# A change to a kernel

A Trainium2 kernel in raw Bass. Each change is traced through the code before it is run; then its result is given, and at the end why.

## The inputs

From the reference program:

~~~python
kernel_name = 'mk_gnn_resnorm_d2_gnn_r8_a703b8'
~~~

The reference program's inputs, by name, type and shape:

~~~text
x: float32 [6250, 160]
src: int32 [200000]
dst: int32 [200000]
edge_attr_16: float32 [200000, 16]
edge_attr_32: float32 [200000, 32]
edge_attr_4: float32 [200000, 4]
node_vec1: float32 [6250, 1]
L0_gnn_W1: float32 [64, 8, 64]
L0_gnn_W2: float32 [32, 8, 64]
L0_gnn_W3: float32 [64, 8, 32]
L0_gnn_W4: float32 [32, 8, 32]
L0_gnn_Wm: float32 [160, 160]
L0_gnn_bm: float32 [160]
L0_gnn_Wu: float32 [320, 160]
L0_gnn_bu: float32 [160]
L1_gnn_Wfc1: float32 [16, 64]
L1_gnn_Wfc2: float32 [64, 192]
L1_gnn_Wsc0: float32 [64, 64]
L1_gnn_Wsc1: float32 [32, 32]
L1_gnn_Wl1_0: float32 [64, 64]
L1_gnn_Wl1_1: float32 [32, 32]
L1_gnn_Wl2_s: float32 [96, 64]
L1_gnn_Wl2_v: float32 [96, 32]
L1_gnn_Wa: float32 [96, 1]
~~~

## The kernel

This version passes the check below. Parts that the changes do not touch are left out, as marked.

~~~python
import concourse.bass as bass
from concourse import mybir
from contextlib import ExitStack
import numpy as np
fp32 = mybir.dt.float32
bf16 = mybir.dt.bfloat16
i32 = mybir.dt.int32
ALU = mybir.AluOpType
ACT = mybir.ActivationFunctionType
AX = mybir.AxisListType
P = 128
N_NODES = 6250
# ... lines 13 to 41 left out
QUAD = 4
QUADS = TILES // QUAD
QUAD_EDGES = QUAD * P
# ... lines 45 to 66 left out
    def sem(n):
        return nc.alloc_semaphore(name=f"{stage}{g.name}_{n}")
# ... lines 69 to 372 left out
def rank_constants(groupings):
    k = np.arange(P)
    gp, hi = k // 32, k % 32
    out = {
# ... lines 377 to 379 left out
        "own_group": np.repeat(gp[:, None] == np.arange(4)[None, :], LO, axis=1).astype(np.float32),
# ... lines 381 to 388 left out
    out["in_last"] = (k[:, None] < (N_EDGES - LAST_QUAD * QUAD_EDGES) // QUAD).astype(np.float32)
    out["tile_slot"] = (QUAD * np.arange(NODES_OUT) % SLOTS_E).astype(np.int32).reshape(1, NODES_OUT)
# ... lines 391 to 399 left out
class Scatter:
    def __init__(self, ctx, nc, s_begun, name, width):
# ... lines 402 to 406 left out
        self.s_begun = s_begun
# ... lines 408 to 418 left out
def scatter_records(nc, pool, S, n_parts, src, dst, R, out):
    def chunk(t, r, first):
# ... lines 421 to 424 left out
        pool.sem_inc(S.s_begun, 1)
# ... lines 426 to 431 left out
        pool.sem_inc(S.s_begun, 1)
        for j in range(CHUNK):
            nc.gpsimd.indirect_dma_start(out=out, out_offset=bass.IndirectOffsetOnAxis(ap=S.place[:, r, j:j + 1], axis=0),
                                         in_=S.stage[:, r, j, :], in_offset=None).then_inc(S.s_out[r], 16)
# ... lines 436 to 442 left out
def load_rank_constants(nc, ctx, sem, A, ident, ident16, iota, first, stage=""):
# ... lines 444 to 474 left out
def gnn_kernel(nc, A, out, scratch):
    D0 = 160
    NS, NV = 64, 32
    VG = 4
# ... lines 479 to 488 left out
    with outer:
# ... lines 490 to 499 left out
        s_begun = sem_in(outer)("begun")
# ... lines 501 to 511 left out
        src_q = sb("src_q", [P, QUADS, QUAD])
        dst_q = sb("dst_q", [P, QUADS, QUAD], bf16)
# ... lines 514 to 518 left out
        with nc.cleanup_on_exit(), ExitStack() as ctx:
            sb, ps = sb_in(ctx), ps_in(ctx)
            def sem(n):
                return nc.alloc_semaphore(name=n)
# ... lines 523 to 532 left out
            with ExitStack() as pro:
# ... lines 534 to 552 left out
                before = sb("before", [P, P])
# ... lines 554 to 580 left out
                with nc.Block() as block:
# ... lines 582 to 600 left out
                    def _(dve):
# ... lines 602 to 642 left out
                        nc.vector.tensor_copy(first_q[:, :], first_f[:, :, :].rearrange("o n (a v) -> o (n a) v", v=QUAD)[:, :, 0])
# ... lines 644 to 784 left out
            with ExitStack() as main:
# ... lines 786 to 820 left out
                spare = [by_node[0:1, r, :, :].rearrange("o c w -> o (c w)")[:, QUAD * QUAD_EDGES:] for r in range(2)]
# ... lines 822 to 837 left out
                with nc.Block() as block:
# ... lines 839 to 875 left out
                    def _(pool):
                        nc.gpsimd.memset(by_node[:, :, :, :], 0.0).then_inc(s_set, 16)
                        nc.gpsimd.memset(stage[:, :, :, :], 1.0).then_inc(s_set, 16)
                        def scatter(t, r, first=False):
                            n = t * 2 + r
                            if not first:
                                pool.wait_ge(s_out[r], t * (16 * EP))
                                pool.sem_inc(s_begun, 1)
                            pool.wait_ge(s_place, n + 1)
                            pool.wait_ge(s_loc, n + 1)
                            for g in range(PAIRS0):
                                pool.wait_ge(s_mev, n * PAIRS0 + (BANKS + g + 1))
                                pool.sem_inc(s_begun, 1)
                                for k in (2 * g, 2 * g + 1):
                                    nc.gpsimd.indirect_dma_start(out=msgs, out_offset=bass.IndirectOffsetOnAxis(ap=place[:, r, k:k + 1], axis=0),
                                                                 in_=stage[:, r, k, :], in_offset=None).then_inc(s_out[r], 16)
# ... lines 892 to 900 left out
                    def _(dve):
# ... lines 902 to 909 left out
                        def places(t, at, key, fresh, s, lo, hi):
                            def find(i):
                                if i >= 2:
                                    dve.wait_ge(s_took, t * UNITS + (i - 1))
                                elif at is not None:
# ... lines 915 to 917 left out
                            def count(i):
# ... lines 919 to 922 left out
                                elif at is not None:
# ... lines 924 to 926 left out
                            def take(i):
                                dve.wait_ge(s_run, t * UNITS + (i + 1))
                                dve.sem_inc(s_begun, 1)
# ... lines 930 to 932 left out
                            if fresh and lo == 0:
# ... lines 934 to 938 left out
                                else:
                                    dve.wait_ge(s_fresh, s + 1)
                                    dve.sem_inc(s_begun, 1)
# ... lines 942 to 947 left out
                            if hi == UNITS:
                                dve.wait_ge(s_took, t * UNITS + UNITS)
                                dve.sem_inc(s_begun, 1)
# ... lines 951 to 981 left out
                        def quad_tables():
# ... lines 983 to 1005 left out
                            every = 2 * QUAD
# ... lines 1007 to 1047 left out
                    def _(act):
# ... lines 1049 to 1115 left out
                        for c, table in enumerate((src_q, dst_q)):
                            for b in range(QB + 1):
                                rows = P if b < QB else QR
                                act.wait_ge(s_quad_ps, c * (QB + 1) + b + 1)
                                nc.scalar.copy(table[:, b * P:b * P + rows, :].rearrange("p j v -> p v j"),
                                               ps_m[b][:, :].rearrange("p (v j) -> p v j", v=QUAD)[:, :, 0:rows]).then_inc(s_tabs, 1)
                    @block.tensor
                    def _(pe):
# ... lines 1124 to 1177 left out
                        pe.sem_inc(s_mev, BANKS)
                        pe.sem_inc(s_msg, PAIRS0)
# ... lines 1180 to 1194 left out
                        for c in range(2):
                            flat = by_node[:, c, :, :].rearrange("p c w -> p (c w)")[:, 0:4 * QUAD_EDGES].rearrange("p (b e) -> p b e", e=QUAD_EDGES)
                            for b in range(QB + 1):
# ... lines 1198 to 1201 left out
                                for v in range(QUAD):
                                    last = nc.tensor.transpose(ps_m[b][:, v * P:v * P + rows], flat[0:rows, b, :].rearrange("p (e v) -> p v e", v=QUAD)[:, v, :],
# ... lines 1204 to 1210 left out
        with nc.cleanup_on_exit(), ExitStack() as ctx:
            sb, ps = sb_in(ctx), ps_in(ctx)
            def sem(n):
                return nc.alloc_semaphore(name=n)
# ... lines 1215 to 1225 left out
            with nc.Block() as block:
# ... lines 1227 to 1257 left out
                def _(dve):
# ... lines 1259 to 1271 left out
                    dve.sem_inc(s_add, BANKSZ)
# ... lines 1273 to 1281 left out
                    dve.sem_inc(s_clear, 1)
# ... lines 1283 to 1289 left out
                def _(pe):
# ... lines 1291 to 1298 left out
                    pe.sem_inc(s_sum, RINGZ)
# ... lines 1300 to 1312 left out
        with nc.cleanup_on_exit(), ExitStack() as ctx:
            sb, ps = sb_in(ctx, "any_"), ps_in(ctx, "any_")
            def sem(n):
                return nc.alloc_semaphore(name="any_" + n)
# ... lines 1317 to 1319 left out
            S1 = Scatter(ctx, nc, s_begun, "edges1", REC1)
            parts0 = [(A["edge_attr_32"], 0)]
            parts1 = [(A["edge_attr_16"], 0), (A["edge_attr_4"], 16)]
            S0 = Scatter(ctx, nc, s_begun, "edges0", REC0)
# ... lines 1324 to 1357 left out
        with nc.cleanup_on_exit(), ExitStack() as ctx:
            sb, ps = sb_in(ctx, "z_"), ps_in(ctx, "z_")
            def sem(n):
                return nc.alloc_semaphore(name="z_" + n)
            RING = 2 * GPB0
# ... lines 1363 to 1376 left out
            rec = sb("rec", [P, RING, VG, REC0])
            xg = sb("xg", [P, RING, VG, D0])
# ... lines 1379 to 1392 left out
            s_rec = [sem(f"rec{r}") for r in range(RING // 2)]
            s_xg = [sem(f"xg{r}") for r in range(RING // 2)]
# ... lines 1395 to 1404 left out
            FREE = {"z": RING, "za": 2, "zb": 2, "o_ps": 2, "o": 1, "win": 1, "acc": 2}
            def load_records(engine, visits, t, i):
                n = t * RING + i
                engine.wait_ge(s_z, n + 1)
                engine.sem_inc(s_begun, 1)
# ... lines 1410 to 1412 left out
            with nc.Block() as block:
                @block.sync
                def _(sp):
                    with sp.If(edges_out_of_order(sp) > 0):
# ... lines 1417 to 1422 left out
                        for i in range(RING // 2):
# ... lines 1424 to 1438 left out
                        for i in range(RING // 2, RING):
                            load_records(sp, range(0, VG - 1), 0, i)
                        with sp.Fori(1, ROUNDS0) as t:
                            with sp.If(t < rounds):
                                for i in range(RING):
                                    load_records(sp, range(0, VG - 1), t, i)
                        sp.sem_inc(s_begun, 1)
                @block.gpsimd
                def _(pool):
                    with pool.If(edges_out_of_order(pool) > 0):
# ... lines 1449 to 1451 left out
                        def group(t, i):
                            n = t * RING + i
                            pool.wait_ge(s_z, n + 1)
                            pool.wait_ge(s_rec[i // 2], (t + 1) * HALF)
                            pool.sem_inc(s_begun, 1)
                            for v in range(VG):
                                nc.gpsimd.indirect_dma_start(out=xg[:, i, v, :], out_offset=None, in_=A["x"],
                                                             in_offset=bass.IndirectOffsetOnAxis(ap=rec[:, i, v, REC0 - 1:REC0].bitcast(i32), axis=0)).then_inc(s_xg[i // 2], 16)
                        with pool.Fori(0, ROUNDS0) as t:
                            with pool.If(t < rounds):
                                for i in range(RING):
                                    group(t, i)
                        pool.sem_inc(s_begun, 1)
                @block.vector
                def _(dve):
                    with dve.If(edges_out_of_order(dve) > 0):
# ... lines 1468 to 1485 left out
                        def products(t, h, g):
                            i, k = h * GPB0 + g, t * 2 + h
                            n = t * RING + i
# ... lines 1489 to 1497 left out
                            dve.wait_ge(s_z, n + (RING - 1))
# ... lines 1499 to 1538 left out
                        dve.sem_inc(s_begun, 1)
                @block.scalar
                def _(act):
                    with act.If(edges_out_of_order(act) > 0):
                        rounds = rounds_of(act, 0)
                        def evacuate(t, h, g):
                            i, k = h * GPB0 + g, t * 2 + h
                            n = t * RING + i
                            if g == 0:
                                act.wait_ge(s_o_ps, k + 1)
                            act.wait_ge(s_z, n + (RING + 1))
# ... lines 1550 to 1564 left out
                        for i in range(RING):
# ... lines 1566 to 1576 left out
                        act.sem_inc(s_begun, 1)
                @block.tensor
                def _(pe):
                    with pe.If(edges_out_of_order(pe) > 0):
                        rounds = rounds_of(pe, 0)
                        def sums(t, h, g):
                            i = h * GPB0 + g
                            n = t * RING + i
# ... lines 1585 to 1639 left out
                        pe.sem_inc(s_begun, 1)
# ... lines 1641 to 1843 left out
                        if not first:
                            pe.wait_ge(s_x1t, j - 1)
                        pe.wait_ge(s_x1, j + 1)
                        nc.tensor.transpose(ps_t[r][:, 0:P], x1[:, r, 0:P], ident[:, :])
                        nc.tensor.transpose(ps_t[r][:, P:2 * P], x1[:, r, NV:D0], ident[:, :]).then_inc(s_t, 1)
                    def products(j, r, first):
                        if not first:
                            pe.wait_ge(s_fo, j - 1)
                            pe.wait_ge(s_bo, j - 1)
                        pe.wait_ge(s_x1t, j + 1)
                        for bank, c in ((ps_f[r], 0), (ps_s[r], D0)):
                            nc.tensor.matmul(bank[:, 0:D0], x1t[:, r, 0, :], wn_a[:, c:c + D0], start=True, stop=False)
                            last = nc.tensor.matmul(bank[:, 0:D0], x1t[:, r, 1, :], wn_b[:, c:c + D0], start=False, stop=True)
                        last.then_inc(s_f, 1)
                    update(0, 0, True)
                    update(0, 1, True)
                    transposes(0, 0, True)
                    update(1, 0, False)
                    transposes(1, 1, True)
                    products(0, 0, True)
                    update(1, 1, False)
                    transposes(2, 0, False)
                    products(1, 1, True)
                    with pe.Fori(2, NODE_TILES // 2) as t:
                        update(t, 0, False)
                        transposes(t * 2 - 1, 1, False)
                        products(t * 2 - 2, 0, False)
                        update(t, 1, False)
                        transposes(t * 2, 0, False)
                        products(t * 2 - 1, 1, False)
                    transposes(NODE_TILES - 1, 1, False)
                    products(NODE_TILES - 2, 0, False)
                    products(NODE_TILES - 1, 1, False)
        acc_ctx.close()
        with ExitStack() as ctx:
            sb, ps, sem = sb_in(ctx, "q_"), ps_in(ctx, "q_"), sem_in(ctx, "q_")
            AHEAD, BATCH = 4, 2 * QUAD
            RING = 2 * AHEAD
            PAIRS = BATCH // 2
            BATCHES = TILES // BATCH
            ROUNDS = BATCHES // AHEAD
            CX, CY, CZ, C0, CB0, CBZ = range(6)
            OUT = D0 + 2
            MORE = P - NV - 1
            wfc1 = sb("wfc1", [P, 2, P])
            wfc2 = sb("wfc2", [P, 192])
            wl2 = sb("wl2", [P, 6, OUT])
            factor2 = sb("factor2", [P, 6])
            in_last = sb("in_last", [P, 1])
            tile_slot = sb("tile_slot", [1, NODES_OUT], i32)
            counted = sb("counted", [P, 3], bf16)
            zero = sb("zero", [P, 1])
            a16 = sb("a16", [P, AHEAD, 2, QUAD * 16])
            a4 = sb("a4", [P, AHEAD, 2, QUAD * 4])
            index = sb("index", [P, AHEAD, BATCH], i32)
            fg = sb("fg", [P, RING, QUAD, D0])
            onehot = sb("onehot", [P, AHEAD, BATCH, 32], bf16)
            onehot_sh = sb("onehot_sh", [P, AHEAD, BATCH, 4, 32])
            scal_t = sb("scal_t", [P, 2, P])
            hot_sum = sb("hot_sum", [P, AHEAD, 2, 32], bf16)
            hidden = sb("hidden", [P, 2, PAIRS, P])
            prod = sb("prod", [P, 2, BATCH, 2, D0])
            sums = sb("sums", [P, SLOTS_E + 1, W1_])
            full = sb("full", [P, 4, W1_])
            ta = sb("ta", [P, 4, 4, 32])
            tb = sb("tb", [P, 2, 4, 32])
            base = sb("base", [P, D0])
            made = sb("made", [P, OUT])
            gate = sb("gate", [P, 4])
            y = sb("y", [P, D0])
            stats = sb("stats", [P, 6])
            mean_var = sb("mean_var", [P, 2])
            std = sb("std", [P, 1])
            rstd = sb("rstd", [P, 1])
            x2 = sb("x2", [P, D0])
            ps_h = ps("ps_h", [P, 2, 512])
            ps_w = ps("ps_w", [P, 2, 2, 2, 256])
            ps_m = ps("ps_m", [P, 512])
            ps_a = ps("ps_a", [P, 512])
            s_zero, s_w, s_prep, s_scaled, s_cnt, s_clean = (sem(n) for n in ("zero", "w", "prep", "scaled", "cnt", "clean"))
            s_harm, s_numbers = sem("harm"), sem("numbers")
            s_a16 = [sem(f"a16_{h}") for h in range(AHEAD)]
            s_a4 = [sem(f"a4_{h}") for h in range(AHEAD)]
            s_fg = [sem(f"fg{i}") for i in range(RING)]
            s_index, s_hot, s_hsum, s_oh = sem("index"), sem("hot"), sem("hsum"), sem("oh")
            s_scal_t, s_h, s_hid, s_wt = (sem(n) for n in ("scal_t", "h", "hid", "wt"))
            s_msg, s_m, s_add = sem("msg"), sem("m"), sem("add")
            s_full, s_clear, s_ft, s_fc, s_fo, s_fr = (sem(n) for n in ("full", "clear", "ft", "fc", "fo", "fr"))
            s_gate, s_y, s_bn, s_var, s_std, s_rstd, s_x2 = (sem(n) for n in ("gate", "y", "bn", "var", "std", "rstd", "x2"))
            s_base, s_out = sem("base"), sem("out")
            WEIGHTS = 16 * (10 + 15 + 3)
            numbers, harmonics = ps_a[:, 0:32], ps_a[:, 32:32 + 4 * BATCH]
            def place_of(v):
                return v % 2 * 2 + v // 2
            def reached(engine, semaphore, value):
                if not isinstance(value, int) or value > 0:
                    engine.wait_ge(semaphore, value)
            with nc.Block() as block:
                @block.sync
                def _(sp):
                    of16 = A["edge_attr_16"].rearrange("p t w -> (p t) w").rearrange("(j p v) w -> p j (v w)", p=P, v=QUAD)
                    of4 = A["edge_attr_4"].rearrange("p t w -> (p t) w").rearrange("(j p v) w -> p j (v w)", p=P, v=QUAD)
                    def load_scalars(t, h):
                        k = t * AHEAD + h
                        reached(sp, s_scal_t, k - AHEAD + 1)
                        sp.dma_start(a16[:, h, :, :], of16[:, bass.ds(k * 2, 2), :]).then_inc(s_a16[h], 16)
                    def load_harmonics(t, h):
                        k = t * AHEAD + h
                        reached(sp, s_oh, k - AHEAD + 1)
                        sp.dma_start(a4[:, h, :, :], of4[:, bass.ds(k * 2, 2), :]).then_inc(s_a4[h], 16)
                    def load_base(i):
                        reached(sp, s_y, i)
                        sp.dma_start(base[:, :], base_tab[bass.ds(i * P, P), :]).then_inc(s_base, 16)
                    def store(i):
                        sp.wait_ge(s_x2, i + 1)
                        sp.dma_start(out[bass.ds(i * P, P), :], x2[:, :]).then_inc(s_out, 16)
                    for h in range(AHEAD):
                        load_scalars(0, h)
                        load_harmonics(0, h)
                    sp.wait_ge(s_zero, 2)
                    for v in range(BATCH):
                        sp.dma_start(wfc1[16 * v:16 * v + 16, v // 2 % 2, v % 2 * 64:v % 2 * 64 + 64], A["Wfc1"]).then_inc(s_w, 16)
                    for v in range(2):
                        sp.dma_start(wfc2[64 * v:64 * v + 64, :], A["Wfc2"]).then_inc(s_w, 16)
                    sp.dma_start(in_last[:, :], A["in_last"]).then_inc(s_w, 16)
                    sp.dma_start(tile_slot[:, :], A["tile_slot"]).then_inc(s_w, 16)
                    S_, V_, A_ = A["Wl2_s"], A["Wl2_v"], A["Wa"]
                    al = D0
                    pieces = [(wl2[0:64, C0, 0:64], S_[0:64, :]), (wl2[0:64, C0, al:al + 1], A_[0:64, :]),
                              (wl2[64:96, C0, 64:96], V_[64:96, :]), (wl2[96:128, C0, 96:128], V_[64:96, :]),
                              (wl2[0:64, CX, 64:96], V_[0:64, :]), (wl2[64:96, CX, 0:64], S_[64:96, :]), (wl2[64:96, CX, al:al + 1], A_[64:96, :]),
                              (wl2[0:64, CY, 96:128], V_[0:64, :]), (wl2[96:128, CY, 0:64], S_[64:96, :]), (wl2[96:128, CY, al:al + 1], A_[64:96, :]),
                              (wl2[0:64, CZ, 128:160], V_[0:64, :]),
                              (wl2[MORE:MORE + NV, CB0, 128:160], V_[64:96, :]), (wl2[P - 1:P, CB0, al + 1:al + 2], A["ident"][0:1, 0:1]),
                              (wl2[MORE:MORE + NV, CBZ, 0:64], S_[64:96, :]), (wl2[MORE:MORE + NV, CBZ, al:al + 1], A_[64:96, :]),
                              (factor2[:, :], A["factor2"])]
                    for tile, dram in pieces:
                        sp.dma_start(tile, dram).then_inc(s_w, 16)
                    def iteration(t, tile=None, stored=None, ahead=True):
                        for h in range(AHEAD):
                            if ahead:
                                load_scalars(t + 1, h)
                                load_harmonics(t + 1, h)
                            if h == 2 and stored is not None:
                                store(stored)
                            if h == 2 and tile is not None:
                                load_base(tile)
                    iteration(0)
                    iteration(1)
                    iteration(2, 0)
                    with sp.Fori(3, ROUNDS - 1) as t:
                        iteration(t, t - DONE_LAG, t - DONE_LAG - 1)
                    iteration(ROUNDS - 1, ROUNDS - 3, ROUNDS - 4, ahead=False)
                    for i in (ROUNDS - 2, ROUNDS - 1):
                        load_base(i)
                        store(i - 1)
                    store(ROUNDS - 1)
                    sp.wait_ge(s_out, 16 * NODES_OUT)
                @block.gpsimd
                def _(pool):
                    def gather(t, i):
                        n = t * RING + i
                        reached(pool, s_msg, n - RING + 1)
                        if i % 2 == 0:
# ... lines 2008 to 2013 stand in the diff
                        gather(0, i)
                    with pool.Fori(1, ROUNDS) as t:
                        for i in range(RING):
                            gather(t, i)
                @block.vector
                def _(dve):
                    nc.vector.memset(wfc1[:, :, :], 0.0).then_inc(s_zero, 1)
                    nc.vector.memset(wl2[:, :, :], 0.0).then_inc(s_zero, 1)
                    nc.vector.memset(sums[:, :, :], 0.0).then_inc(s_prep, 1)
                    nc.vector.memset(counted[:, 0:1], 1.0).then_inc(s_prep, 1)
                    nc.vector.memset(counted[:, 2:3], 0.0).then_inc(s_prep, 1)
                    nc.vector.memset(zero[:, :], 0.0).then_inc(s_prep, 1)
                    nc.vector.memset(ps_m[:, :], 0.0).then_inc(s_clean, 1)
                    def onehots(t, h):
                        k = t * AHEAD + h
                        reached(dve, s_m, (k - AHEAD + 1) * 2)
                        dve.sem_inc(s_begun, 1)
                        oh = onehot[:, h, :, :]
                        nc.vector.tensor_tensor(oh, numbers.unsqueeze(1).broadcast_to([P, BATCH, 32]),
                                                dst_q[:, bass.ds(k * 2, 2), :].rearrange("p j v -> p (j v)").unsqueeze(2).broadcast_to([P, BATCH, 32]),
                                                ALU.is_equal).then_inc(s_hot, 1)
                        dve.wait_ge(s_hot, k + 1)
                        with nc.allow_low_precision("sums of four zeros and ones are exact"):
                            nc.vector.tensor_reduce(hot_sum[:, h, :, :], oh.rearrange("p (g v) m -> p g m v", v=QUAD), AX.X, ALU.add).then_inc(s_hsum, 1)
                        dve.wait_ge(s_a4[h], (t + 1) * 16)
                        reached(dve, s_oh, k)
                        nc.vector.tensor_copy(harmonics, a4[:, h, :, :].rearrange("p g w -> p (g w)")).then_inc(s_harm, 1)
                        dve.wait_ge(s_harm, k + 1)
                        nc.vector.tensor_tensor(onehot_sh[:, h, :, :, :], oh.unsqueeze(2).broadcast_to([P, BATCH, 4, 32]),
                                                harmonics.rearrange("p (v c) -> p v c", c=4).unsqueeze(3).broadcast_to([P, BATCH, 4, 32]),
                                                ALU.mult).then_inc(s_oh, 1)
                    def scalars(t, h):
                        k = t * AHEAD + h
                        reached(dve, s_h, k - 1)
                        dve.wait_ge(s_a16[h], (t + 1) * 16)
                        nc.vector.transpose(scal_t[:, h % 2, :], a16[:, h, :, :].rearrange("p g w -> p (g w)")).then_inc(s_scal_t, 1)
                    def message(t, h, g):
                        i, k = h * 2 + g, t * AHEAD + h
                        reached(dve, s_m, (k - 2) * 2 + g + 1)
                        dve.wait_ge(s_fg[i], (t + 1) * (16 * QUAD))
                        dve.wait_ge(s_wt, k * 2 + g + 1)
                        w = ps_w[:, g, :, :, :].rearrange("p v b w -> p (v b) w")
                        at = slice(g * QUAD, (g + 1) * QUAD)
                        for part, c in enumerate((0, 64)):
                            nc.vector.tensor_tensor(prod[:, h % 2, at, part, 0:NS], w[:, :, c:c + NS], fg[:, i, :, 0:NS], ALU.mult)
                        for part, c in enumerate((128, 160)):
                            last = nc.vector.tensor_tensor(prod[:, h % 2, at, part, NS:D0].rearrange("p v (i u) -> p v i u", u=NV),
                                                           w[:, :, c:c + NV].unsqueeze(2).broadcast_to([P, QUAD, 3, NV]),
                                                           fg[:, i, :, NS:D0].rearrange("p v (i u) -> p v i u", u=NV), ALU.mult)
                        last.then_inc(s_msg, 1)
                    def add(j):
                        slots = [dve.value_load(slot_q[0:1, c, bass.ds(j, 1)], min_val=0, max_val=SLOTS_E) for c in range(2)]
                        dve.wait_ge(s_m, j + 1)
                        dve.sem_inc(s_begun, 1)
                        for c in range(2):
                            reached(dve, s_add, j * 2 + c)
                            if c == 0:
                                dve.sem_inc(s_begun, 1)
                            at = sums[:, bass.ds(slots[c], 1), :].rearrange("p o w -> p (o w)")
                            nc.vector.scalar_tensor_tensor(at, ps_m[:, 0:W1_], split_q[:, c, bass.ds(j, 1)], at, ALU.mult, ALU.add).then_inc(s_add, 1)
                    def clear(i):
                        slot = dve.value_load(tile_slot[0:1, bass.ds(i, 1)], min_val=0, max_val=SLOTS_E - 4)
                        dve.wait_ge(s_full, i + 1)
                        dve.sem_inc(s_begun, 1)
                        nc.vector.tensor_copy(sums[:, bass.ds(slot, 4), :].rearrange("p b w -> p (b w)"), zero[:, :].broadcast_to([P, 4 * W1_])).then_inc(s_clear, 1)
                        dve.wait_ge(s_clear, i + 1)
                    def finish(i):
                        dve.wait_ge(s_fr, i + 1)
                        nc.vector.tensor_scalar(gate[:, 0:1], made[:, D0 + 1:D0 + 2], 1.0, None, ALU.max).then_inc(s_gate, 1)
                        dve.wait_ge(s_gate, i * 4 + 1)
                        nc.vector.reciprocal(gate[:, 1:2], gate[:, 0:1]).then_inc(s_gate, 1)
                        dve.wait_ge(s_gate, i * 4 + 2)
                        nc.vector.tensor_scalar(gate[:, 2:3], gate[:, 1:2], vec[:, bass.ds(i, 1)], None, ALU.mult).then_inc(s_gate, 1)
                        dve.wait_ge(s_gate, i * 4 + 3)
                        nc.vector.tensor_scalar(gate[:, 3:4], made[:, D0:D0 + 1], gate[:, 2:3], gate[:, 2:3], ALU.mult, ALU.mult).then_inc(s_gate, 1)
                        dve.wait_ge(s_gate, i * 4 + 4)
                        dve.wait_ge(s_base, (i + 1) * 16)
                        nc.vector.scalar_tensor_tensor(y[:, :], made[:, 0:D0], gate[:, 3:4], base[:, :], ALU.mult, ALU.add).then_inc(s_y, 1)
                        dve.wait_ge(s_y, i + 1)
                        nc.vector.bn_stats(stats[:, :], y[:, :]).then_inc(s_bn, 1)
                        dve.wait_ge(s_w, WEIGHTS)
                        dve.wait_ge(s_bn, i + 1)
                        nc.vector.bn_aggr(mean_var[:, :], stats[:, :]).then_inc(s_var, 1)
                    def normalise(i):
                        dve.wait_ge(s_std, i + 1)
                        nc.vector.reciprocal(rstd[:, :], std[:, :]).then_inc(s_rstd, 1)
                        reached(dve, s_out, i * 16)
                        dve.wait_ge(s_rstd, i + 1)
                        nc.vector.tensor_scalar(x2[:, :], y[:, :], mean_var[:, 0:1], rstd[:, :], ALU.subtract, ALU.mult).then_inc(s_x2, 1)
                    def iteration(t, tile=None, before=None, last=False):
                        for h in range(AHEAD):
                            k = t * AHEAD + h
                            if not (last and h >= AHEAD - 2):
                                scalars(t + (h + 2) // AHEAD, (h + 2) % AHEAD)
                            message(t, h, 0)
                            if not (isinstance(k, int) and k == 0):
                                add(k * 2 - 1)
                            message(t, h, 1)
                            add(k * 2)
                            if not (last and h == AHEAD - 1):
                                onehots(t + (h + 1) // AHEAD, (h + 1) % AHEAD)
                            if h == 1 and tile is not None:
                                clear(tile)
                            if h == 1 and before is not None:
                                normalise(before)
                            if h == 3 and tile is not None:
                                finish(tile)
                    nc.vector.tensor_copy(numbers, iota[:, 0:32]).then_inc(s_numbers, 1)
                    scalars(0, 0)
                    scalars(0, 1)
                    dve.wait_ge(s_numbers, 1)
                    onehots(0, 0)
                    dve.wait_ge(s_w, WEIGHTS)
                    nc.vector.tensor_tensor(wl2[:, :, :], wl2[:, :, :], factor2[:, :].unsqueeze(2).broadcast_to([P, 6, OUT]), ALU.mult).then_inc(s_scaled, 1)
                    nc.vector.tensor_copy(counted[:, 1:2], in_last[:, :]).then_inc(s_cnt, 1)
                    dve.wait_ge(s_prep, 4)
                    iteration(0)
                    iteration(1)
                    iteration(2, 0)
                    with dve.Fori(3, ROUNDS - 1) as t:
                        iteration(t, t - DONE_LAG, t - DONE_LAG - 1)
                    iteration(ROUNDS - 1, ROUNDS - 3, ROUNDS - 4, last=True)
                    add(2 * BATCHES - 1)
                    normalise(ROUNDS - 3)
                    for i in (ROUNDS - 2, ROUNDS - 1):
                        finish(i)
                        normalise(i)
                @block.scalar
                def _(act):
                    def silu(k, par):
                        reached(act, s_wt, (k - 1) * 2)
                        act.wait_ge(s_h, k + 1)
                        for b in range(2):
                            last = nc.scalar.activation(hidden[:, par, :, b * 64:b * 64 + 64].rearrange("p b (a e) -> p b a e", a=2),
                                                        ps_h[:, b, 0:2 * P].rearrange("p (a b e) -> p b a e", a=2, b=PAIRS), ACT.Silu, scale=0.25)
                        last.then_inc(s_hid, 1)
                    def indices(t, h):
                        k = t * AHEAD + h
                        for i in (2 * h, 2 * h + 1):
                            reached(act, s_fg[i], t * (16 * QUAD))
                        act.sem_inc(s_begun, 1)
                        nc.scalar.copy(index[:, h, :], src_q[:, bass.ds(k * 2, 2), :].rearrange("p j v -> p (j v)")).then_inc(s_index, 1)
                    def take(i, added):
                        slot = act.value_load(tile_slot[0:1, bass.ds(i, 1)], min_val=0, max_val=SLOTS_E - 4)
                        act.wait_ge(s_add, added)
                        reached(act, s_ft, i * 2)
                        act.sem_inc(s_begun, 1)
                        nc.scalar.copy(full[:, :, :], sums[:, bass.ds(slot, 4), :]).then_inc(s_full, 1)
                    def features(i, half):
                        reached(act, s_fo, i)
                        act.wait_ge(s_ft, i * 2 + half + 1)
                        for b, (tile, c) in enumerate(((ta, 4), (tb, 2))):
                            nc.scalar.copy(tile[:, :, 2 * half:2 * half + 2, :],
                                           ps_h[:, b, 256:256 + 64 * c].rearrange("p (q c n) -> p c q n", q=2, c=c)).then_inc(s_fc, 1)
                    def result(i):
                        reached(act, s_y, i)
                        act.wait_ge(s_fo, i + 1)
                        nc.scalar.copy(made[:, :], ps_h[:, 0, 256:256 + OUT]).then_inc(s_fr, 1)
                    def deviation(i):
                        act.wait_ge(s_var, i + 1)
                        nc.scalar.activation(std[:, :], mean_var[:, 1:2], ACT.Sqrt, bias=eps[:, :]).then_inc(s_std, 1)
                    def iteration(t, tile=None, before=None, last=False):
                        for h in range(AHEAD):
                            k = t * AHEAD + h
                            if tile is not None:
                                if h == 0:
                                    take(tile, t * (4 * AHEAD) - 4)
                                if h in (1, 2):
                                    features(tile, h - 1)
                                if h == 3:
                                    result(tile)
                            if not last or h < AHEAD - 1:
                                silu(k + 1, (h + 1) % 2)
                            if not last:
                                indices(t + 1, h)
                            if h == 0 and before is not None:
                                deviation(before)
                    for h in range(AHEAD):
                        indices(0, h)
                    act.wait_ge(s_w, WEIGHTS)
                    silu(0, 0)
                    iteration(0)
                    iteration(1)
                    iteration(2, 0)
                    with act.Fori(3, ROUNDS - 1) as t:
                        iteration(t, t - DONE_LAG, t - DONE_LAG - 1)
                    iteration(ROUNDS - 1, ROUNDS - 3, ROUNDS - 4, last=True)
                    deviation(ROUNDS - 3)
                    for i in (ROUNDS - 2, ROUNDS - 1):
                        take(i, 4 * BATCHES)
                        for half in range(2):
                            features(i, half)
                        result(i)
                        deviation(i)
                @block.tensor
                def _(pe):
                    def hidden_layer(k, par):
                        reached(pe, s_hid, k)
                        pe.wait_ge(s_scal_t, k + 1)
                        for a in (0, 2, 1, 3):
                            rows = slice(a // 2 * 64, a // 2 * 64 + 64)
                            last = nc.tensor.matmul(ps_h[:, a // 2, a % 2 * P:a % 2 * P + P], wfc1[rows, a % 2, :], scal_t[rows, par, :],
                                                    start=True, stop=True, tile_position=(a // 2 * 64, 0))
                        last.then_inc(s_h, 1)
                    def edge_weights(k, par, g):
                        pe.wait_ge(s_hid, k + 1)
                        reached(pe, s_msg, (k - 1) * 2 + g + 1)
                        for b in range(2):
                            for half in range(2):
                                rows = slice(64 * half, 64 * half + 64)
                                last = nc.tensor.matmul(ps_w[:, g, half, b, 0:192], hidden[rows, par, 2 * g + b, :], wfc2[rows, :],
                                                        start=True, stop=True, tile_position=(64 * half, 0))
                        last.then_inc(s_wt, 1)
                    def node_sums(k, h, g, ones):
                        j = k * 2 + g
                        pe.wait_ge(s_oh, k + 1)
                        pe.wait_ge(s_msg, j + 1)
                        reached(pe, s_add, j * 2)
                        for v in range(QUAD):
                            oh_sh = onehot_sh[:, h, g * QUAD + v, :, :].rearrange("p c m -> p (c m)")
                            for c in range(4):
                                strip = slice(32 * c, 32 * c + 32)
                                nc.tensor.matmul(ps_m[strip, 0:D0], oh_sh[:, strip], prod[:, h % 2, g * QUAD + place_of(v), 1 if c < 3 else 0, :],
                                                 start=(v == 0), stop=(c < 3 and v == QUAD - 1), tile_position=(0, 32 * c))
# ... lines 2238 to 2241 left out
                    def features(i, half, k):
                        reached(pe, s_hid, k)
# ... lines 2244 to 2246 left out
                        else:
                            reached(pe, s_fr, i)
# ... lines 2249 to 2253 left out
                    def products(i, k):
                        reached(pe, s_hid, k)
# ... lines 2256 to 2301 left out
        with ExitStack() as ctx:
            sb, ps, sem = sb_in(ctx, "e_"), ps_in(ctx, "e_"), sem_in(ctx, "e_")
            AHEAD = 4
            RING = AHEAD * GPB1
# ... lines 2306 to 2312 left out
            fg = sb("fg", [P, RING, VG, D0])
# ... lines 2314 to 2328 left out
            s_fg = [sem(f"fg{i}") for i in range(AHEAD)]
# ... lines 2330 to 2341 left out
            def load_records(engine, visits, t, h, first):
                k = t * AHEAD + h
                if not first:
# ... lines 2345 to 2347 left out
                    engine.sem_inc(s_begun, 1)
# ... lines 2349 to 2351 left out
            with nc.Block() as block:
# ... lines 2353 to 2371 left out
                def _(pool):
                    with pool.If(edges_out_of_order(pool) > 0):
                        rounds = rounds_of(pool, 1)
                        nc.gpsimd.memset(wfc1[:, :, :], 0.0).then_inc(s_zero, 1)
                        def group(t, i, first):
                            n = t * RING + i
                            if not first:
                                pool.wait_ge(s_msg, n - RING + 1)
                            pool.wait_ge(s_rec[i // GPB1], (t + 1) * LOADED)
                            pool.sem_inc(s_begun, 1)
                            for v in range(VG):
                                nc.gpsimd.indirect_dma_start(out=fg[:, i, v, :], out_offset=None, in_=f_tab,
                                                             in_offset=bass.IndirectOffsetOnAxis(ap=rec[:, i // GPB1, i % GPB1 * VG + v, REC1 - 2:REC1 - 1].bitcast(i32), axis=0)).then_inc(s_fg[i // GPB1], 16)
                        for i in range(RING):
                            group(0, i, True)
                        with pool.Fori(1, ROUNDS1) as t:
                            with pool.If(t < rounds):
                                for i in range(RING):
                                    group(t, i, False)
                @block.vector
                def _(dve):
                    with dve.If(edges_out_of_order(dve) > 0):
# ... lines 2394 to 2416 left out
                        def message(t, h, g, step, first):
                            i, k = h * GPB1 + g, t * AHEAD + h
                            if step == 0:
                                if g == 0 and not first:
                                    dve.wait_ge(s_m, (k - 1) * PAIRS)
                                dve.wait_ge(s_fg[h], (t + 1) * LOADED)
# ... lines 2423 to 2426 left out
                            if step < 2:
                                nc.vector.tensor_tensor(to[:, :, 0:NS], w[:, :, c:c + NS], fg[:, i, :, 0:NS], ALU.mult)
                            else:
                                last = nc.vector.tensor_tensor(to[:, :, NS:D0].rearrange("p v (i u) -> p v i u", u=NV),
                                                               w[:, :, c:c + NV].unsqueeze(2).broadcast_to([P, VG, 3, NV]),
                                                               fg[:, i, :, NS:D0].rearrange("p v (i u) -> p v i u", u=NV), ALU.mult)
# ... lines 2433 to 2474 left out
                def _(act):
                    with act.If(edges_out_of_order(act) > 0):
# ... lines 2477 to 2514 left out
                        with act.Fori(1, ROUNDS1 - 1) as t:
# ... lines 2516 to 2518 left out
                            with act.If(t == rounds - 2):
# ... lines 2520 to 2526 left out
                                act.sem_inc(s_begun, 1)
# ... lines 2528 to 2875 left out
~~~

## The check

Each version is built for the chip and then run in the instruction-level simulator with its race detector on. The run must end, and the outputs must be finite and agree with the reference within bounds. A version can fail by a data race, a semaphore race, a deadlock, NaN or inf, wrong values, a read of memory that it has not written, or a refusal by the build. The simulator fills memory that was never written with NaN and refuses most reads of bytes that still belong to an earlier tile.

## Change 1, to the kernel above

~~~diff
--- before.py
+++ after.py
@@ -2008,6 +2008,12 @@
                             pool.wait_ge(s_index, t * AHEAD + i // 2 + 1)
                         pool.sem_inc(s_begun, 1)
                         for v in range(QUAD):
+                            if v >= 2:
+                                pool.wait_ge(s_fg[i], t * (16 * QUAD) + (v - 1) * 16)
+                            elif i > 0:
+                                pool.wait_ge(s_fg[i - 1], t * (16 * QUAD) + (QUAD - 1 + v) * 16)
+                            else:
+                                reached(pool, s_fg[RING - 1], t * (16 * QUAD) + (v - 1) * 16)
                             nc.gpsimd.indirect_dma_start(out=fg[:, i, place_of(v), :], out_offset=None, in_=f_tab,
                                                          in_offset=bass.IndirectOffsetOnAxis(ap=index[:, i // 2, i % 2 * QUAD + v:i % 2 * QUAD + v + 1], axis=0)).then_inc(s_fg[i], 16)
                     for i in range(RING):
~~~

### Trace

1. The single hunk is inside `gather(t, i)`, in the `for v in range(QUAD)` loop on the Pool queue. Before each indirect gather it adds one wait.
   - For `v >= 2` the wait is on `s_fg[i]` at `t*64 + (v-1)*16`.
   - For `v < 2` and `i > 0` it is on `s_fg[i-1]` at `t*64 + (3+v)*16`.
   - For `i == 0` it is on `s_fg[7]` at `t*64 + (v-1)*16`, through `reached`.
   - `QUAD = 4`, `AHEAD = 4` and `RING = 2 * AHEAD = 8`. No buffer, shape or index changes; the gather and its `.then_inc(s_fg[i], 16)` stay.

2. Names and legality. `s_fg = [sem(f"fg{i}") for i in range(RING)]` gives eight semaphores, so `i - 1` and `RING - 1` are in range. `reached` is defined in the enclosing scope. In the first trip `t = 0, i = 0` its values are -16 and 0, and `if not isinstance(value, int) or value > 0` skips both. In the loop `pool.Fori(1, ROUNDS)`, `t` is a runtime value and the smallest target is 64 - 16 = 48, which is positive.

3. Can a wait be unreachable? Each gather adds 16, so `s_fg[i]` holds 64 per finished round.
   - Trip t = 0, i = 0: v = 2 wants 16 and v = 3 wants 32; v = 0 and v = 1 were issued before and supply 32.
   - i = 1: v = 0 wants `s_fg[0] >= 48`, v = 1 wants 64; all four gathers of group 0 are already issued.
   - t = 1, i = 0: v = 0 wants `s_fg[7] >= 48`, v = 1 wants 64; round 0 supplies 64.
   - A middle trip t = 5, i = 3, v = 2 wants `s_fg[3] >= 336`, and the supply is 320 + 32.
   - In the last round, t = ROUNDS - 1, the same offsets hold.

   Every target counts gathers issued earlier on Pool, and a DMA already issued needs no later Pool instruction to complete. No cycle comes from these waits.

4. Does any consumer lose its ordering? `message` still waits `dve.wait_ge(s_fg[i], (t + 1) * (16 * QUAD))`, the whole group's count, and the gather still waits on `s_msg` at `n - RING + 1` before it overwrites `fg[:, i]`. The index reuse in `indices` waits for `t * (16 * QUAD)`, also a complete round. Data ordering is therefore unchanged, and extra waiting cannot change the values.

5. Which increments can meet the new waits? Take t = 0, i = 0. v = 0 and v = 1 are issued with no wait between them, both with `.then_inc(s_fg[i], 16)` on `s_fg[0]`. Then v = 2 waits `s_fg[0] >= 16` while both are outstanding. The DMA page of the Trainium skill says the semaphore climbs by single increments from up to 16 engines that finish independently, and that two DMAs in flight on one semaphore can fill each other's count. So 16 may be the whole of v = 0, the whole of v = 1, or a mixture such as 9 and 7.

6. Does the shared Pool queue close that? The same page states that completion is not ordered between DMAs through one engine or queue, and that nothing orders them across the 16 engines. Issue order on Pool thus does not fix whose increments arrive. Nor is there a wait before v = 2 that drains v = 0: the v = 1 wait concerns group `i - 1` (or 7), never `s_fg[i]`.

7. The remaining targets, by the same test. v = 3 wants 32 of `s_fg[i]`, but the v = 2 wait proved only 16, so v = 0, 1 and 2 may all be partly outstanding: 32 out of 48 is again ambiguous. At v = 0 of the next group the target 48 of `s_fg[i-1]` lies below 64 with four gathers issued, also ambiguous. Only the v = 1 targets (64 per round) equal everything issued, and those are clean. The pattern recurs in each round and at `s_fg[RING - 1]`.

8. Do the printed waits of the kernel already do this with DMAs? The `s_fg`, `s_a16`, `s_base` and `s_w` waits in this section name the full count of what was issued, so the partial targets are new here. The buffers themselves remain guarded, as step 4 showed, so no data race or wrong number comes with it.

9. Weighing. The only fault is the partial count: `pool.wait_ge(s_fg[i], t * (16 * QUAD) + (v - 1) * 16)` is met by different gathers' increments, first at t = 0, i = 0, v = 2. Deadlock, build refusal and values are closed. The forecast is a semaphore race; the residual doubt is whether the detector treats Pool-queue gathers as completing in order.

Verdict before the run: it fails with a semaphore race (chance of passing: 22 in 100).

### Result

The version failed with a semaphore race.

~~~text
SemaphoreRace: Pool (I-12076) waits for semaphore $140 q_fg0 >= 16, which can be met by Pool (I-12070) (incremented it to 16) and also by Pool (I-12073) (incremented it to 32): on hardware the wait may pass after either.
~~~

## Trying a fix

Step 5 found this fault: `q_fg0` is `s_fg[0]`; I-12070 and I-12073 match the gathers v = 0 and v = 1, and 16 is the v = 2 target. Giving two gathers in flight separate counters repairs it; splitting by parity keeps the window of two, and mends step 7's targets too.

~~~diff
--- before.py
+++ after.py
@@ -1925,5 +1925,5 @@
             s_a16 = [sem(f"a16_{h}") for h in range(AHEAD)]
             s_a4 = [sem(f"a4_{h}") for h in range(AHEAD)]
-            s_fg = [sem(f"fg{i}") for i in range(RING)]
+            s_fg = [[sem(f"fg{i}_{a}") for a in range(2)] for i in range(RING)]
             s_index, s_hot, s_hsum, s_oh = sem("index"), sem("hot"), sem("hsum"), sem("oh")
             s_scal_t, s_h, s_hid, s_wt = (sem(n) for n in ("scal_t", "h", "hid", "wt"))
@@ -2010,11 +2010,11 @@
                         for v in range(QUAD):
                             if v >= 2:
-                                pool.wait_ge(s_fg[i], t * (16 * QUAD) + (v - 1) * 16)
+                                pool.wait_ge(s_fg[i][v % 2], t * (8 * QUAD) + 16)
                             elif i > 0:
-                                pool.wait_ge(s_fg[i - 1], t * (16 * QUAD) + (QUAD - 1 + v) * 16)
+                                pool.wait_ge(s_fg[i - 1][v % 2], (t + 1) * (8 * QUAD))
                             else:
-                                reached(pool, s_fg[RING - 1], t * (16 * QUAD) + (v - 1) * 16)
+                                reached(pool, s_fg[RING - 1][v % 2], t * (8 * QUAD))
                             nc.gpsimd.indirect_dma_start(out=fg[:, i, place_of(v), :], out_offset=None, in_=f_tab,
-                                                         in_offset=bass.IndirectOffsetOnAxis(ap=index[:, i // 2, i % 2 * QUAD + v:i % 2 * QUAD + v + 1], axis=0)).then_inc(s_fg[i], 16)
+                                                         in_offset=bass.IndirectOffsetOnAxis(ap=index[:, i // 2, i % 2 * QUAD + v:i % 2 * QUAD + v + 1], axis=0)).then_inc(s_fg[i][v % 2], 16)
                     for i in range(RING):
                         gather(0, i)
@@ -2057,5 +2057,6 @@
                         i, k = h * 2 + g, t * AHEAD + h
                         reached(dve, s_m, (k - 2) * 2 + g + 1)
-                        dve.wait_ge(s_fg[i], (t + 1) * (16 * QUAD))
+                        for a in range(2):
+                            dve.wait_ge(s_fg[i][a], (t + 1) * (8 * QUAD))
                         dve.wait_ge(s_wt, k * 2 + g + 1)
                         w = ps_w[:, g, :, :, :].rearrange("p v b w -> p (v b) w")
@@ -2157,5 +2158,6 @@
                         k = t * AHEAD + h
                         for i in (2 * h, 2 * h + 1):
-                            reached(act, s_fg[i], t * (16 * QUAD))
+                            for a in range(2):
+                                reached(act, s_fg[i][a], t * (8 * QUAD))
                         act.sem_inc(s_begun, 1)
                         nc.scalar.copy(index[:, h, :], src_q[:, bass.ds(k * 2, 2), :].rearrange("p j v -> p (j v)")).then_inc(s_index, 1)
~~~

Each parity counter gains 32 a round, and before every gather the previous gather of its parity has been waited for, so each target equals all that was issued on its counter. The vector and scalar waits now require both counters at the round's full count, which keeps the data ordering. The new risks are eight more semaphores, likely available, and a use of `s_fg` in a left-out line, which is unlikely. No deadlock arises. Chance of passing: 88 in 100.

The patched version passed the check.

The patched version passes; it was not run on a chip. The patch cures the fault: each parity counter has at most one gather outstanding when it is waited on, and the window of two gathers stays. Each wait now names one certain gather, where the count of change 1 could be met by either of two. The cost is eight more semaphores and one more wait in each place where `message` and `indices` wait. The pass also settles the forecast's doubt about `s_fg` in left-out lines. No other printed place needs mending.

## Why change 1 failed

A wait for part of a DMA semaphore's count does not say which DMA has finished while several are in flight on it, because DMAs on one queue complete in no fixed order: the rule of the Trainium skill's DMA page. An increment of a DMA still in flight that the wait does not count is safe only if it is ordered after the wait or after the increments that the wait counts. The increments of v = 0 and v = 1 have neither order at the v = 2 wait. Before the change, `message` and `indices` waited only for complete rounds of `s_fg[i]`.

On a chip, passing early would only let more gathers overlap. `message` still waits for all 64, and `s_msg` guards reuse of `fg`, so no data is harmed.

The trace in hindsight. The forecast was right, and for the real cause. Steps 5 and 6 decided it and hold. Recounting also bears out the numbers of steps 2, 3 and 7: 48 as the smallest loop target, 336 against 352 at t = 5, i = 3, v = 2, 32 of 48 at v = 3, and 48 of 64 at the next group's v = 0. The 28 transfers in `s_w` match `WEIGHTS`, as step 8 needs. Step 9's doubt, whether the detector takes Pool gathers as completing in order, is settled: it does not. The later ambiguous targets of step 7 are not shown by the failing run, since the message names only the first; the patched version has none of them.

To carry over. When a change adds a throttle wait on a DMA semaphore, check that its target equals everything issued on that semaphore so far, or that every DMA it leaves out was issued only after the counted ones had completed. A smaller target with two DMAs outstanding can be met by either, even on one queue.
